# A change to a kernel

A Trainium2 kernel in raw Bass. Each change is traced through the code before it is run; then its result is given, and at the end why.

## The inputs

From the reference program:

~~~python
kernel_name = 'mk_conv_seq_d1_conv_nchw32_8a6eb4'
~~~

The reference program's inputs, by name, type and shape:

~~~text
x: float32 [8, 32, 512, 512]
L0_conv_w_yl: float32 [32, 32, 42, 42]
L0_conv_w_yh: float32 [32, 32, 3, 42, 42]
~~~

## The kernel

This version passes the check below. Lines that stand in the diff are not repeated here, as marked.

~~~python
from contextlib import ExitStack
import numpy as np
import concourse.bass as bass
from concourse import mybir
from concourse.alu_op_type import AluOpType as ALU
F32 = mybir.dt.float32
P = 128
BATCH, CHANNELS, SIZE = 8, 32, 512
IMAGES = BATCH * CHANNELS
ROW_RUN = SIZE // P
SEGS = SIZE // P
BANDS, COEFS = 2, 42
ROWS = BANDS * COEFS
NEAR, STEP3, TILE = 25, 16, 32
SLOTS = 8
TURNS = IMAGES // SLOTS
TURNS_BATCH = CHANNELS // SLOTS
GROUP = 4
# ... lines 19 to 31 stand in the diff
               -0.031582039318031156, 0.0005538422009938016, 0.004777257511010651, -0.00107730108499558])
TAPS = len(LO)
HI = LO[::-1] * np.where(np.arange(TAPS) % 2, -1.0, 1.0)
LEVELS = 4
def analysis(n, taps):
    out = (n + TAPS - 1) // 2
    pad = (2 * (out - 1) - n + TAPS) // 2
    m = np.zeros((out, n))
    for r in range(out):
        for k in range(TAPS):
            c = 2 * r + k - pad
            c = -1 - c if c < 0 else c
            c = 2 * n - 1 - c if c >= n else c
            m[r, c] += taps[k]
    return m
def synthesis(n, taps):
    m = np.zeros((2 * n + 2 - TAPS, n))
    for s in range(m.shape[0]):
        for r in range(n):
            k = s + TAPS - 2 - 2 * r
            if 0 <= k < TAPS:
                m[s, r] = taps[k]
    return m
def low(levels):
    a, s, sizes = np.eye(SIZE), np.eye(SIZE), [SIZE]
    for _ in range(levels):
        a = analysis(sizes[-1], LO) @ a
        s = s @ synthesis(a.shape[0], LO)[:sizes[-1]]
        sizes.append(a.shape[0])
    return a, s, sizes[-1]
A3H, A4, A3W = 0, 128, 464
SW, SH, EYE, NEG = 592, 1104, 1616, 1744
CONSTS = NEG + 32
def constants():
    a, s, n = low(LEVELS - 1)
    last = np.concatenate([analysis(n, t) for t in (LO, HI)])
    back = np.concatenate([s @ synthesis(COEFS, t)[:n] for t in (LO, HI)], axis=1)
    c = np.zeros((P, CONSTS))
    for g in range(SEGS):
        part = slice(TILE * g, TILE * g + TILE)
        near = slice(STEP3 * g, STEP3 * g + NEAR)
        for r in range(ROW_RUN):
            at = A3H + TILE * r
            c[part, at:at + NEAR] = a[near, P * g + r:P * g + P:ROW_RUN].T
        for m in range(GROUP):
            turned = TILE * ((g + m) % SEGS)
            c[turned:turned + NEAR, A4 + ROWS * m:A4 + ROWS * (m + 1)] = last[:, near].T
        at = A3W + TILE * g
        c[:, at:at + NEAR] = a[near, P * g:P * g + P].T
    c[:ROWS, SW:SW + SIZE] = back.T
    for r in range(ROW_RUN):
        c[:ROWS, SH + P * r:SH + P * r + P] = back[r::ROW_RUN].T
# ... lines 84 to 92 stand in the diff
        def sb(name, shape):
            return ctx.enter_context(nc.sbuf_tensor(name, shape, F32))
        def sem(name):
            return ctx.enter_context(nc.semaphore(name))
        def sems(name, n):
# ... lines 98 to 128 stand in the diff
        x_loaded = sems("x_loaded", SLOTS)
        h_done = sems("h_done", HALVES)
        h_begun = sem("h_begun")
        h_copied = sem("h_copied")
        t_done = sem("t_done")
        t_copied = sem("t_copied")
        w_done = sem("w_done")
        w_copied = sem("w_copied")
        c_done = sem("c_done")
# ... lines 138 to 149 stand in the diff
        picked = sems("picked", 2)
        s_done = sems("s_done", 2)
        s_copied = sems("s_copied", 2)
        o_done = sems("o_done", 2)
        added = sems("added", 2)
        x_stored = sems("x_stored", SLOTS)
        early_loaded = sems("early_loaded", EARLY)
        early_stored = sem("early_stored")
# ... lines 158 to 166 stand in the diff
            for c in range(SLOTS):
                sp.dma_start(x_sb[:, c], x_rows[c]).then_inc(x_loaded[c], 16)
            with sp.Fori(1, TURNS) as t:
                for c in range(SLOTS):
# ... lines 171 to 206 stand in the diff
            def refill(c, t, first):
                sp.wait_ge(x_stored[c], 16 * (t - (c < EARLY)))
                sp.dma_start(x_sb[:, c], x_rows[first + c]).then_inc(x_loaded[c], 16)
            def after_first(c):
                if 2 <= c < 2 + EARLY:
                    refill(c - 2, 2, IMAGES - 3 * SLOTS)
                elif c >= 2:
                    refill(c - 2, 1, IMAGES - 2 * SLOTS)
            def after_second(c):
                if c < 2:
                    refill(c + SLOTS - 2, 1, IMAGES - 2 * SLOTS)
                elif c >= 2 + EARLY:
                    refill(c - 2, 2, IMAGES - 3 * SLOTS)
            for c in range(0, SLOTS, 2):
                store(c, 0, IMAGES - SLOTS)
                store(c + 1, 0, IMAGES - SLOTS)
                after_first(c)
                after_first(c + 1)
            for c in range(0, SLOTS, 2):
                for d in (c, c + 1):
                    if d < EARLY:
                        sp.wait_ge(added[1], SLOTS + d + 2)
                        sp.dma_start(out_rows[IMAGES - 2 * SLOTS + d], early[d]).then_inc(early_stored, 16)
                    else:
                        store(d, 1, IMAGES - 2 * SLOTS)
                after_second(c)
                after_second(c + 1)
            with sp.Fori(2, TURNS - 1) as t:
                first = t * -SLOTS + (IMAGES - SLOTS)
                after = t * -SLOTS + (IMAGES - 2 * SLOTS)
                for c in range(0, SLOTS, 2):
                    store(c, t, first)
                    store(c + 1, t, first)
                    for d in (c, c + 1):
                        if d < 2:
                            refill(d + SLOTS - 2, t, first)
                        else:
                            refill(d - 2, t + 1, after)
            for c in range(0, SLOTS, 2):
                store(c, TURNS - 1, 0)
                store(c + 1, TURNS - 1, 0)
                for d in (c, c + 1):
                    if d < 2:
                        refill(d + SLOTS - 2, TURNS - 1, 0)
            sp.wait_ge(early_stored, 16 * EARLY)
            for c in range(SLOTS):
                sp.wait_ge(x_stored[c], 16 * (TURNS - (c < EARLY)))
# ... lines 254 to 261 stand in the diff
                for m in range(GROUP):
                    pe.wait_ge(x_loaded[GROUP * a + m], 16 * (t + 1))
                pe.wait_ge(h_copied, GROUP * n)
                pe.sem_inc(h_begun, 1)
                for r in range(ROW_RUN):
                    for g in range(SEGS):
                        part = slice(TILE * g, TILE * g + TILE)
                        for m in range(GROUP):
                            to = TILE * ((g + m) % SEGS)
                            last = nc.tensor.matmul(ps[to:to + TILE, m], const[part, A3H + TILE * r:A3H + TILE * r + TILE],
                                                    x_sb[part, GROUP * a + m, r], start=r == 0, stop=r == ROW_RUN - 1)
                last.then_inc(h_done[a], 1)
            def turn_stage(a, t, m):
                n = GROUP * (HALVES * t + a) + m
                pe.wait_ge(h_copied, n + 1)
                if m >= 2:
                    pe.wait_ge(t_copied, n - 1)
                else:
                    pe.wait_ge(t_copied, GROUP * (HALVES * t + a))
                for k in range(SEGS):
                    last = nc.tensor.matmul(ps[:, 4 + m % 2, ROWS * k:ROWS * k + ROWS], along_h[:, m, P * k:P * k + P],
                                            const[:, A4 + ROWS * m:A4 + ROWS * (m + 1)], start=True, stop=True)
                last.then_inc(t_done, 1)
            def w_stage(n, after=None):
                pe.wait_ge(t_copied, GROUP * n + GROUP)
                if after is not None:
                    pe.wait_ge(m_copied, STEPS * after + STEPS)
                for k in range(SEGS):
                    at = A3W + TILE * k
                    last = nc.tensor.matmul(ps[TILE * k:TILE * k + TILE, 6, 0:GROUP * ROWS], const[:, at:at + TILE],
                                            turned[:, k].rearrange("p m r -> p (m r)"), start=True, stop=True)
                last.then_inc(w_done, 1)
            def last_stage(n):
                pe.wait_ge(w_copied, n + 1)
                pe.wait_ge(c_copied, n)
                nc.tensor.matmul(ps[0:ROWS, 7, 0:GROUP * ROWS], const[:, A4:A4 + ROWS], third,
                                 start=True, stop=True).then_inc(c_done, 1)
            def channels_stage(v, b):
                if v == 0:
                    pe.wait_ge(c_copied, CHANNELS // GROUP * (b + 1))
# ... lines 302 to 308 stand in the diff
                last.then_inc(m_done, 1)
            def turn1(t, first=False, batch=None):
                for a in range(HALVES):
                    n = HALVES * t + a
                    h_stage(a, t)
                    before = not first or a > 0
                    if before:
                        w_stage(n - 1, after=batch if a else None)
                    turn_stage(a, t, 0)
                    if before:
                        last_stage(n - 1)
                    for m in range(1, GROUP):
                        turn_stage(a, t, m)
                        if batch is not None and a == 0:
                            channels_stage(2 * m - 2, batch)
                            channels_stage(2 * m - 1, batch)
            turn1(0, first=True)
            with pe.Fori(1, TURNS_BATCH) as t:
                turn1(t)
            with pe.Fori(1, BATCH) as b:
                turn1(TURNS_BATCH * b, batch=b - 1)
                with pe.Fori(1, TURNS_BATCH) as r:
                    turn1(TURNS_BATCH * b + r)
            w_stage(HALVES * TURNS - 1)
# ... lines 333 to 367 stand in the diff
                                            start=True, stop=True, is_transpose=True)
                last.then_inc(d_done, 1)
            def spread_stage(c, t):
                p, n = c % 2, SLOTS // 2 * t + c // 2
                pe.wait_ge(picked[p], n + 1)
                pe.wait_ge(s_copied[p], n + 1)
                nc.tensor.matmul(ps[0:ROWS, p], pick[:, p], const[:, SW:SW + SIZE],
                                 start=True, stop=True).then_inc(s_done[p], 1)
            def out_stage(c, t):
                p, n = c % 2, SLOTS * t + c
                pe.wait_ge(s_copied[p], SLOTS // 2 * t + c // 2 + 2)
                for half in range(2):
                    pe.wait_ge(added[half], n + 1)
                    for k in (2 * half, 2 * half + 1):
                        last = nc.tensor.matmul(ps[:, 2 + k], const[:, SH + P * k:SH + P * k + P], spread[:, p],
                                                start=True, stop=True)
                    last.then_inc(o_done[half], 1)
            def turn2(t, last=False, batch=None):
                for c in range(SLOTS):
                    if c < SLOTS - 1:
                        spread_stage(c + 1, t)
                    elif not last:
                        spread_stage(0, t + 1)
                    out_stage(c, t)
# ... lines 392 to 400 stand in the diff
                    turn2(TURNS_BATCH * k + r)
                turn2(TURNS_BATCH * k + TURNS_BATCH - 1, batch=k + 1)
            with pe.Fori(TURNS - TURNS_BATCH, TURNS - 1) as t:
                turn2(t)
            turn2(TURNS - 1, last=True)
# ... lines 406 to 414 stand in the diff
            def copy_c(n):
                i = (GROUP * n) & (CHANNELS - GROUP)
                act.wait_ge(c_done, n + 1)
                nc.scalar.copy(coef[0:ROWS, :, bass.ds(i, GROUP)],
                               ps[0:ROWS, 7, 0:GROUP * ROWS].rearrange("p (m r) -> p r m", m=GROUP),
                               ).then_inc(c_copied, 1)
# ... lines 421 to 427 stand in the diff
                for a in range(HALVES):
                    for m in range(GROUP):
                        copy_h(a, t, m)
                    if not first or a > 0:
                        copy_c(HALVES * t + a - 1)
                    if batch is not None and a == 0:
                        for v in range(STEPS):
                            copy_m(v, batch)
            turn1(0, first=True)
            with act.Fori(1, TURNS_BATCH) as t:
                turn1(t)
            with act.Fori(1, BATCH) as b:
                turn1(TURNS_BATCH * b, batch=b - 1)
                with act.Fori(1, TURNS_BATCH) as r:
                    turn1(TURNS_BATCH * b + r)
# ... lines 443 to 490 stand in the diff
                p, n = c % 2, SLOTS // 2 * t + c // 2
                act.wait_ge(s_done[p], n + 1)
                act.wait_ge(o_done[1], SLOTS * t + c)
                nc.scalar.copy(spread[0:ROWS, p], ps[0:ROWS, p]).then_inc(s_copied[p], 1)
            def turn2(t, last=False, batch=None):
                for c in range(SLOTS):
                    if batch is not None and 2 <= c <= 4:
                        copy_delta(2 * (c - 2), batch)
                        copy_delta(2 * (c - 2) + 1, batch)
                    if c < SLOTS - 2:
# ... lines 501 to 507 stand in the diff
                    elif not last:
                        copy_spread(0, t + 1)
# ... lines 510 to 518 stand in the diff
            with act.Fori(0, BATCH - 1) as k:
                with act.Fori(0, TURNS_BATCH - 1) as r:
                    turn2(TURNS_BATCH * k + r)
                turn2(TURNS_BATCH * k + TURNS_BATCH - 1, batch=k + 1)
            with act.Fori(TURNS - TURNS_BATCH, TURNS - 1) as t:
                turn2(t)
            turn2(TURNS - 1, last=True)
        @block.vector
        def _(dve):
            for a in range(2):
                dve.sem_inc(added[a], 1)
            nc.vector.memset(diag[:], 0.0).then_inc(diag_cleared, 1)
            def copy_turned(a, t, m):
                dve.wait_ge(t_done, GROUP * (HALVES * t + a) + m + 1)
                nc.vector.tensor_copy(turned[:, :, m], ps[:, 4 + m % 2, 0:SEGS * ROWS].rearrange("p (k r) -> p k r", k=SEGS),
                                      ).then_inc(t_copied, 1)
            def copy_w(n):
                dve.wait_ge(w_done, n + 1)
                nc.vector.tensor_copy(third, ps[:, 6, 0:GROUP * ROWS]).then_inc(w_copied, 1)
            def turn1(t, first=False):
                for a in range(HALVES):
                    if not first or a > 0:
                        copy_w(HALVES * t + a - 1)
                    for m in range(GROUP):
                        copy_turned(a, t, m)
            turn1(0, first=True)
# ... lines 545 to 571 stand in the diff
                    part = rows[:, 2 * half:2 * half + 2]
                    nc.vector.tensor_tensor(part, ps[:, 2 + 2 * half:4 + 2 * half], part,
                                            ALU.add).then_inc(added[half], 1)
            for c in range(SLOTS):
                add(c, 0, x_sb[:, c])
            for c in range(SLOTS):
                if c < EARLY:
                    dve.wait_ge(early_loaded[c], 16)
                    add(c, 1, early[c])
                else:
                    dve.wait_ge(x_loaded[c], 16 * (TURNS + 1))
                    add(c, 1, x_sb[:, c])
            with dve.Fori(2, TURNS) as t:
                for c in range(SLOTS):
                    dve.wait_ge(x_loaded[c], 16 * (TURNS + t - (c < EARLY)))
                    add(c, t, x_sb[:, c])
def kernel(x, L0_conv_w_yl, L0_conv_w_yh):
    import concourse.bacc as bacc
    from concourse.bass_utils import run_bass_kernel_spmd
    w = np.concatenate([np.asarray(L0_conv_w_yl)[:, :, None], np.asarray(L0_conv_w_yh)], axis=2)
    w = w.reshape(CHANNELS, CHANNELS, BANDS, BANDS, COEFS, COEFS)
    w = w.transpose(0, 1, 3, 4, 2, 5).reshape(CHANNELS, CHANNELS, LINES, Q, PARTS, U)
# ... lines 594 to 601 stand in the diff
    out = nc.dram_tensor("out", (BATCH, CHANNELS, SIZE, SIZE), F32, kind="ExternalOutput").ap()
    wavelet_mix_kernel(nc, *args, out)
    r = run_bass_kernel_spmd(nc, [arrays], core_ids=[0])
    return r.results[0]["out"]
~~~

## The check

Each version is built for the chip and then run in the instruction-level simulator with its race detector on. The run must end, and the outputs must be finite and agree with the reference within bounds. A version can fail by a data race, a semaphore race, a deadlock, NaN or inf, wrong values, a read of memory that it has not written, or a refusal by the build. The simulator fills memory that was never written with NaN and refuses most reads of bytes that still belong to an earlier tile. The race detector takes semaphore waits and drains, with what follows from them, as order. Queue order serves between TensorE's matmuls and transposes, except in the row-tile case below; on another engine it does not order a compute instruction's write after an earlier compute instruction's read, whatever the distance. It also counts as data races, when nothing orders them, two engines on one PSUM bank and 32-partition quadrant, reads included; two matmuls from different row tiles of one tiling mode into one bank and quadrant; and two Pool instructions in which different Q7 cores both read or both write the same 16 partitions, the cores being counted from each operand's start partition. A wait on an engine's compute instruction covers its earlier compute instructions. Most reads of SBUF or PSUM bytes last written under another tensor's name are refused, padding included.

## Change 1, to the kernel above

~~~diff
--- before.py
+++ after.py
@@ -19,13 +19,15 @@
 HALVES = SLOTS // GROUP
 Q = 4
 LINES = ROWS // Q
-STEPS = -(-LINES // 4)
 FULL = LINES // 4
+STEPS = FULL + 1
 U = 14
 PARTS = ROWS // U
-WBUFS = 3
+GROUP3 = PARTS // 2
 QB = Q * BATCH
 W_CHUNK = U * 4 * CHANNELS
+REST = (U, U // 2)
+REST_BANK = 4
 EARLY = 6
 LO = np.array([0.11154074335008017, 0.4946238903983854, 0.7511339080215775, 0.3152503517092432,
                -0.22626469396516913, -0.12976686756709563, 0.09750160558707936, 0.02752286553001629,
@@ -84,9 +86,11 @@
     c[:, EYE:EYE + P] = np.eye(P)
     c[:, NEG:NEG + 32] = -np.tile(np.eye(32), (4, 1))
     return c.astype(np.float32)
-def lines(v):
-    return 4 if v < FULL else LINES - 4 * FULL
-def wavelet_mix_kernel(nc, x, w_full, w_rest, consts, out):
+def lines(s):
+    return 4 if s else 1
+def first_row(s):
+    return 4 * Q * (s - 1) if s else 4 * Q * FULL
+def wavelet_mix_kernel(nc, x, w_full, w_left_in, consts, out):
     x_rows = x.rearrange("b i (p r) w -> (b i) p r w", r=ROW_RUN)
     out_rows = out.rearrange("b i (p r) w -> (b i) p r w", r=ROW_RUN)
     with ExitStack() as ctx:
@@ -98,31 +102,51 @@
             return [sem(f"{name}{i}") for i in range(n)]
         const = sb("const", [P, CONSTS])
         x_sb = sb("x_sb", [P, SLOTS, ROW_RUN, SIZE])
-        mix_sb = sb("mix_sb", [P, STEPS, BATCH, 4, ROWS])
+        mix_sb = sb("mix_sb", [P, STEPS, 4, ROWS, BATCH])
         pick = sb("pick", [P, 2, ROWS])
-        spread = sb("spread", [P, 2, SIZE])
+        now = sb("now", [P, 4, GROUP3 * U, BATCH])
+        assert 4 * GROUP3 * U * BATCH >= 2 * SIZE
+        first_stage = const[:, 0:Q * ROWS]
+        assert Q * ROWS <= SW
+        spread = now[:].rearrange("p l u b -> p (l u b)")[:, 0:2 * SIZE].rearrange("p (a w) -> p a w", a=2)
         IMAGE = ROW_RUN * SIZE
-        work = sb("work", [P, EARLY * IMAGE])
-        along_h = work[:, 0:GROUP * SIZE].rearrange("p (m w) -> p m w", m=GROUP)
-        at = GROUP * SIZE
+        RING = 2 * IMAGE + CHANNELS * ROWS
+        DIAG = RING + PARTS * W_CHUNK
+        WORK = DIAG + 2 * 4 * U * QB
+        work = sb("work", [P, WORK])
+        along_h = work[:, 0:IMAGE].rearrange("p (m w) -> p m w", m=GROUP)
+        at = IMAGE
         turned = work[:, at:at + SEGS * GROUP * ROWS].rearrange("p (k m r) -> p k m r", k=SEGS, m=GROUP)
         at += SEGS * GROUP * ROWS
         third = work[:, at:at + GROUP * ROWS]
-        at += GROUP * ROWS
-        coef = work[:, at:at + CHANNELS * ROWS].rearrange("p (r i) -> p r i", i=CHANNELS)
-        used = at + CHANNELS * ROWS
-        free = (EARLY * IMAGE - used) // IMAGE
-        early = work[:, :].rearrange("p (a r w) -> p a r w", a=EARLY, r=ROW_RUN)
-        early = [early[:, (e - free) % EARLY] for e in range(EARLY)]
-        both = sb("both", [P, WBUFS * W_CHUNK + 2 * 4 * U * QB])
-        w_sb = both[:, 0:WBUFS * W_CHUNK].rearrange("p (a n) -> p a n", a=WBUFS)
-        at = WBUFS * W_CHUNK
-        diag = both[:, at:at + 2 * 4 * U * QB].rearrange(
-            "p (a l u n) -> p a l u n", a=2, l=4, u=U)
-        delta = both[:, 0:2 * CHANNELS * ROWS].rearrange("p (a r) -> p a r", r=ROWS)
-        assert 2 * CHANNELS * ROWS <= at
-        stage = both[:, at:at + STEPS * Q * ROWS].rearrange("p (v r) -> p v r", v=STEPS)
+        assert at + GROUP * ROWS <= 2 * IMAGE
+        coef = work[:, 2 * IMAGE:RING].rearrange("p (r i) -> p r i", i=CHANNELS)
+        w_sb = work[:, RING:DIAG].rearrange("p (a n) -> p a n", a=PARTS)
+        w_left = work[:, RING + 4 * W_CHUNK:RING + 4 * W_CHUNK + ROWS * CHANNELS].rearrange(
+            "p (r o) -> p r o", o=CHANNELS)
+        assert ROWS * CHANNELS <= 2 * W_CHUNK
+        diag = work[:, DIAG:WORK].rearrange("p (a l u n) -> p a l u n", a=2, l=4, u=U)
+        early = [0, IMAGE] + [RING + IMAGE * e for e in range(EARLY - 2)]
+        early = [work[:, e:e + IMAGE].rearrange("p (r w) -> p r w", r=ROW_RUN) for e in early]
+        APART = -(-(RING + IMAGE * (EARLY - 2) - 2 * IMAGE) // ROWS)
+        at = 2 * IMAGE + (APART + CHANNELS) * ROWS
+        delta = work[:, 2 * IMAGE:at].rearrange("p (a r) -> p a r", r=ROWS)
+        assert at + STEPS * Q * ROWS <= WORK
+        stage = work[:, at:at + STEPS * Q * ROWS].rearrange("p (v r) -> p v r", v=STEPS)
         ps = ctx.enter_context(nc.psum_tensor("ps", [P, 8, 512], F32))
+        def diag_of(j):
+            return diag[:, j % 2, :, 0:REST[j] if j < 2 else U]
+        def lines_of(j):
+            if j < 2:
+                at = 4 * REST[0] * j
+                return mix_sb[:, 0, 0, at:at + 4 * REST[j]].rearrange("p (l u) b -> p l u b", l=4)
+            v, c = divmod(j - 2, PARTS)
+            return mix_sb[:, v + 1, :, U * c:U * c + U]
+        def left_of(j, l):
+            u = REST[j]
+            at = 4 * REST[0] * j + u * l
+            of = ps[32 * l:32 * l + 32, REST_BANK + j, 0:u * QB].rearrange("p (u q b) -> p q u b", q=Q, b=BATCH)
+            return mix_sb[0:CHANNELS, 0, :, at:at + u], of
         const_loaded = sem("const_loaded")
         cleared = sem("cleared")
         diag_cleared = sem("diag_cleared")
@@ -138,12 +162,17 @@
         c_copied = sem("c_copied")
         m_done = sem("m_done")
         m_copied = sem("m_copied")
-        w_loaded = sems("w_loaded", WBUFS)
+        left_loaded = sem("left_loaded")
+        w_loaded = sems("w_loaded", PARTS)
+        neg_begun = sem("neg_begun")
+        now_copied = sem("now_copied")
+        first_staged = sem("first_staged")
+        neg_done = sem("neg_done")
         low_built = sems("low_built", 2)
         high_built = sems("high_built", 2)
         mixed = sems("mixed", 2)
-        mixed_copied = sems("mixed_copied", 2)
-        first_staged = sem("first_staged")
+        mixed_copied = sem("mixed_copied")
+        left_copied = sem("left_copied")
         staged = sem("staged")
         d_done = sem("d_done")
         d_copied = sem("d_copied")
@@ -158,9 +187,8 @@
         block = ctx.enter_context(nc.Block())
         @block.gpsimd
         def _(pool):
-            nc.gpsimd.memset(mix_sb[:, FULL], 0.0).then_inc(cleared, 1)
+            nc.gpsimd.memset(mix_sb[:, 0], 0.0).then_inc(cleared, 1)
             nc.gpsimd.memset(pick[:], 0.0).then_inc(cleared, 1)
-            nc.gpsimd.memset(spread[:], 0.0).then_inc(cleared, 1)
         @block.sync
         def _(sp):
             sp.dma_start(const[:], consts).then_inc(const_loaded, 16)
@@ -171,36 +199,28 @@
                     if c % GROUP == 0:
                         sp.wait_ge(h_done[c // GROUP], t)
                     sp.dma_start(x_sb[:, c], x_rows[SLOTS * t + c]).then_inc(x_loaded[c], 16)
-            def load_w(c, v, weights):
-                sp.dma_start(w_sb[:, c % WBUFS, 0:weights.shape[-1]], weights).then_inc(w_loaded[c % WBUFS], 16)
-            def weights_used(c, v):
-                sp.wait_ge(mixed[c % 2], PARTS // 2 * v + c // 2 + 2)
+            def load_w(p):
+                sp.dma_start(w_sb[:, p % PARTS], w_full[p]).then_inc(w_loaded[p % PARTS], 16)
+            def pieces_mixed(j):
+                sp.wait_ge(mixed[j % 2], j // 2 + 1)
             def load_early(e):
                 sp.dma_start(early[e], x_rows[IMAGES - 2 * SLOTS + e]).then_inc(early_loaded[e], 16)
-            for c in range(WBUFS):
-                load_w(c, 0, w_full[c])
-            for e in range(free):
+            sp.dma_start(w_left, w_left_in).then_inc(left_loaded, 16)
+            for p in range(4):
+                load_w(p)
+            sp.wait_ge(t_done, TURNS * SLOTS)
+            load_early(0)
+            sp.wait_ge(c_done, TURNS * HALVES)
+            load_early(1)
+            for p in range(4, PARTS * FULL):
+                if p < PARTS:
+                    pieces_mixed(1)
+                else:
+                    pieces_mixed(p - PARTS + 2)
+                load_w(p)
+            for e in range(2, EARLY):
+                pieces_mixed(PARTS * (FULL - 1) + e - 1 + 2)
                 load_early(e)
-            for c in range(WBUFS, PARTS):
-                weights_used(c - WBUFS, 0)
-                load_w(c, 0, w_full[c])
-                sp.wait_ge(m_done, STEPS * BATCH)
-                load_early(free + c - WBUFS)
-            with sp.Fori(1, FULL) as v:
-                for c in range(PARTS):
-                    if c < WBUFS:
-                        weights_used(c + PARTS - WBUFS, v - 1)
-                    else:
-                        weights_used(c - WBUFS, v)
-                    load_w(c, v, w_full[PARTS * v + c])
-            for e in range(free + WBUFS, EARLY):
-                load_early(e)
-            for c in range(PARTS):
-                if c < WBUFS:
-                    weights_used(c + PARTS - WBUFS, FULL - 1)
-                else:
-                    weights_used(c - WBUFS, FULL)
-                load_w(c, FULL, w_rest[c])
             def store(c, t, first):
                 sp.wait_ge(added[1], SLOTS * t + c + 2)
                 sp.dma_start(out_rows[first + c], x_sb[:, c]).then_inc(x_stored[c], 16)
@@ -254,8 +274,8 @@
         @block.tensor
         def _(pe):
             for a in range(2):
-                pe.sem_inc(mixed[a], 1)
                 pe.sem_inc(o_done[a], 1)
+            pe.sem_inc(d_copied, 1)
             pe.wait_ge(const_loaded, 16)
             def h_stage(a, t):
                 n = HALVES * t + a
@@ -302,7 +322,7 @@
                 if v >= 2:
                     pe.wait_ge(m_copied, STEPS * b + v - 1)
                 for n in range(lines(v)):
-                    h = Q * (4 * v + n)
+                    h = first_row(v) + Q * n
                     last = nc.tensor.matmul(ps[:, 6 + v % 2, P * n:P * n + ROWS],
                                             coef[0:ROWS, h:h + Q].rearrange("p q i -> p (q i)"),
                                             const[0:ROWS, EYE:EYE + ROWS], start=True, stop=True, is_transpose=True)
@@ -333,35 +353,91 @@
             last_stage(HALVES * TURNS - 1)
             for v in range(STEPS):
                 channels_stage(v, BATCH - 1)
-            def mix(c, v, n):
-                a, wb = c % 2, c % WBUFS
-                w = w_sb[:, wb, 0:U * n * CHANNELS].rearrange("p (u l o) -> p u l o", u=U, l=n)
-                pe.wait_ge(low_built[a], PARTS // 2 * v + c // 2 + 1)
-                pe.wait_ge(high_built[a], PARTS // 2 * v + c // 2 + 1)
-                pe.wait_ge(mixed_copied[a], PARTS // 2 * v + c // 2 + 1)
-                for l in range(n):
-                    nc.tensor.matmul(ps[32 * l:32 * l + 32, a, 0:U * QB], const[:, NEG:NEG + CHANNELS],
-                                     diag[:, a, l].rearrange("p u n -> p (u n)"), start=True, stop=False)
-                pe.wait_ge(w_loaded[wb], 16 * (PARTS // WBUFS * v + c // WBUFS + 1))
-                for u in range(U):
-                    for l in range(n):
-                        last = nc.tensor.matmul(ps[32 * l:32 * l + 32, a, QB * u:QB * u + QB],
+            def take_away(g, i, n):
+                if i == 0:
+                    pe.wait_ge(now_copied, (n + 4) // 4 if type(n) is int else n)
+                else:
+                    pe.wait_ge(neg_done, n)
+                pe.sem_inc(neg_begun, 1)
+                for j in range(GROUP3):
+                    c, q = GROUP3 * g + j, (i + j) % Q
+                    part = slice(32 * q, 32 * q + 32)
+                    for l in range(4):
+                        to = ps[32 * l:32 * l + 32, c, 0:U * QB].rearrange("p (u q b) -> p q u b", q=Q, b=BATCH)
+                        last = nc.tensor.matmul(to[:, q], const[part, NEG:NEG + CHANNELS],
+                                                now[part, l, U * j:U * j + U], start=i == 0, stop=False)
+                last.then_inc(neg_done, 1)
+            def mix_left(j):
+                u_all = REST[j]
+                pe.wait_ge(low_built[j], 1)
+                pe.wait_ge(high_built[j], 1)
+                for l in range(4):
+                    nc.tensor.matmul(ps[32 * l:32 * l + 32, REST_BANK + j, 0:u_all * QB], const[:, NEG:NEG + CHANNELS],
+                                     diag_of(j)[:, l].rearrange("p u n -> p (u n)"), start=True, stop=False)
+                pe.wait_ge(left_loaded, 16)
+                for u in range(u_all):
+                    for l in range(4):
+                        last = nc.tensor.matmul(ps[32 * l:32 * l + 32, REST_BANK + j, QB * u:QB * u + QB],
+                                                w_left[:, 4 * REST[0] * j + u_all * l + u], diag[:, j, l, u],
+                                                start=False, stop=u == u_all - 1)
+                last.then_inc(mixed[j], 1)
+            def mix(c, v, columns):
+                a = c % 2
+                w = w_sb[:, c].rearrange("p (u l o) -> p u l o", u=U, l=4)
+                if columns.start == 0:
+                    pe.wait_ge(low_built[a], PARTS // 2 * v + c // 2 + 2)
+                    pe.wait_ge(high_built[a], PARTS // 2 * v + c // 2 + 2)
+                    pe.wait_ge(w_loaded[c], 16 * v + 16)
+                for u in columns:
+                    for l in range(4):
+                        last = nc.tensor.matmul(ps[32 * l:32 * l + 32, c, QB * u:QB * u + QB],
                                                 w[:, u, l], diag[:, a, l, u], start=False, stop=u == U - 1)
-                last.then_inc(mixed[a], 1)
+                if columns.stop == U:
+                    last.then_inc(mixed[a], 1)
+            def first_coefs(v):
+                pe.wait_ge(first_staged, v + 1)
+                pe.wait_ge(d_copied, v + 1)
+                for q in range(Q):
+                    last = nc.tensor.matmul(ps[0:ROWS, 6, P * q:P * q + P], first_stage[:, ROWS * q:ROWS * (q + 1)],
+                                            const[:, EYE:EYE + P], start=True, stop=True, is_transpose=True)
+                last.then_inc(d_done, 1)
+            early_half, late_half = range(0, U // 2), range(U // 2, U)
+            take_away(0, 0, 0)
+            take_away(0, 1, 1)
+            mix_left(0)
+            take_away(0, 2, 2)
+            mix_left(1)
+            take_away(0, 3, 3)
             with pe.Fori(0, FULL) as v:
-                for c in range(PARTS):
-                    mix(c, v, 4)
-            for c in range(PARTS):
-                mix(c, FULL, lines(FULL))
-            for a in range(2):
-                pe.wait_ge(mixed_copied[a], STEPS * PARTS // 2 + 1)
-            def coefs_stage(v, k, first=False):
-                if first:
-                    pe.wait_ge(first_staged, v + 1)
-                else:
-                    pe.wait_ge(staged, STEPS * (k - 1) + v + 1)
-                if v >= 2:
-                    pe.wait_ge(d_copied, STEPS * k + v - 1)
+                n = 8 * v + 4
+                mix(0, v, early_half)
+                pe.wait_ge(mixed_copied, 4 + PARTS * v)
+                pe.wait_ge(left_copied, 4)
+                take_away(1, 0, 2 * v + 2)
+                mix(0, v, late_half)
+                take_away(1, 1, n + 1)
+                mix(1, v, early_half)
+                take_away(1, 2, n + 2)
+                mix(1, v, late_half)
+                take_away(1, 3, n + 3)
+                mix(2, v, early_half)
+                mix(2, v, late_half)
+                first_coefs(v)
+                mix(3, v, early_half)
+                pe.wait_ge(mixed_copied, 4 + PARTS * v + GROUP3)
+                take_away(0, 0, 2 * v + 3)
+                mix(3, v, late_half)
+                take_away(0, 1, n + 5)
+                mix(4, v, early_half)
+                take_away(0, 2, n + 6)
+                mix(4, v, late_half)
+                take_away(0, 3, n + 7)
+                mix(5, v, early_half)
+                mix(5, v, late_half)
+            first_coefs(FULL)
+            def coefs_stage(v, k):
+                pe.wait_ge(staged, STEPS * (k - 1) + v + 1)
+                pe.wait_ge(d_copied, STEPS * k + v)
                 for q in range(Q):
                     last = nc.tensor.matmul(ps[0:ROWS, 6 + v % 2, P * q:P * q + P],
                                             stage[:, v, ROWS * q:ROWS * (q + 1)], const[:, EYE:EYE + P],
@@ -392,9 +468,8 @@
                     if batch is not None and 1 <= c <= 3:
                         coefs_stage(2 * (c - 1), batch)
                         coefs_stage(2 * (c - 1) + 1, batch)
-            for v in range(STEPS):
-                coefs_stage(v, 0, first=True)
-            pe.wait_ge(cleared, 3)
+            pe.wait_ge(cleared, 2)
+            pe.wait_ge(now_copied, 2 * FULL + 1)
             spread_stage(0, 0)
             with pe.Fori(0, BATCH - 1) as k:
                 with pe.Fori(0, TURNS_BATCH - 1) as r:
@@ -406,9 +481,8 @@
         @block.scalar
         def _(act):
             for a in range(2):
-                act.sem_inc(mixed_copied[a], 1)
                 act.sem_inc(s_copied[a], 1)
-            act.wait_ge(cleared, 3)
+            act.wait_ge(cleared, 2)
             def copy_h(a, t, m):
                 act.wait_ge(h_done[a], t + 1)
                 nc.scalar.copy(along_h[:, m], ps[:, m]).then_inc(h_copied, 1)
@@ -421,7 +495,7 @@
             def copy_m(v, b):
                 n = lines(v)
                 act.wait_ge(m_done, STEPS * b + v + 1)
-                nc.scalar.copy(mix_sb[:, v, b, 0:n],
+                nc.scalar.copy(mix_sb[:, v, 0:n, :, b],
                                ps[:, 6 + v % 2, 0:P * n].rearrange("p (l r) -> p l r", l=n)[:, :, 0:ROWS],
                                ).then_inc(m_copied, 1)
             def turn1(t, first=False, batch=None):
@@ -443,48 +517,61 @@
             copy_c(HALVES * TURNS - 1)
             for v in range(STEPS):
                 copy_m(v, BATCH - 1)
-            def build_high(c, v, n):
-                a = c % 2
-                act.wait_ge(mixed[a], PARTS // 2 * v + c // 2 + 1)
-                for q in range(Q - 1, Q):
-                    part = slice(32 * q, 32 * q + 32)
-                    src = mix_sb[part, v, :, 0:n, U * c:U * c + U].rearrange("p b l u -> p l u b")
-                    last = nc.scalar.copy(diag[part, a, 0:n, :, BATCH * q:BATCH * (q + 1)], src)
-                last.then_inc(high_built[a], 1)
-            def copy_mixed(c, v, n):
-                a = c % 2
-                act.wait_ge(mixed[a], PARTS // 2 * v + c // 2 + 2)
-                nc.scalar.copy(mix_sb[0:32 * n, v, :, :, U * c:U * c + U],
-                               ps[0:32 * n, a, 0:U * QB].rearrange("p (u q b) -> p b q u", q=Q, b=BATCH),
-                               ).then_inc(mixed_copied[a], 1)
+            def build_high(j):
+                a, part = j % 2, slice(32 * (Q - 1), 32 * Q)
+                if j >= 2:
+                    act.wait_ge(mixed[a], j // 2)
+                nc.scalar.copy(diag_of(j)[part, :, :, BATCH * (Q - 1):BATCH * Q], lines_of(j)[part]).then_inc(high_built[a], 1)
+            def copy_mixed(j):
+                act.wait_ge(mixed[j % 2], j // 2 + 1)
+                v, c = divmod(j - 2, PARTS)
+                nc.scalar.copy(mix_sb[:, v + 1, :, U * c:U * c + U],
+                               ps[:, c, 0:U * QB].rearrange("p (u q b) -> p q u b", q=Q, b=BATCH),
+                               ).then_inc(mixed_copied, 1)
+            def copy_left(j, l):
+                act.wait_ge(mixed[j], 1)
+                to, of = left_of(j, l)
+                nc.scalar.copy(to, of).then_inc(mixed_copied, 1)
+            def copy_delta(v, k):
+                n, h = lines(v), first_row(v)
+                bank = (6 + v % 2) if type(k) is not int else 6
+                act.wait_ge(d_done, STEPS * k + v + 1)
+                to = delta[0:ROWS, bass.ds(APART * (k & 1), CHANNELS), h:h + Q * n]
+                of = ps[0:ROWS, bank].rearrange("p (q l o) -> p o l q", q=Q, l=4)[:, :, 0:n]
+                nc.scalar.copy(to.rearrange("p o (l q) -> p o l q", q=Q), of).then_inc(d_copied, 1)
+            def copy_first(v):
+                act.wait_ge(mixed_copied, 4 + PARTS * v)
+                if v:
+                    act.wait_ge(d_done, v)
+                else:
+                    act.wait_ge(left_copied, 4)
+                nc.scalar.copy(first_stage[:].rearrange("p (q r) -> p q r", q=Q), mix_sb[:, v, :, :, BATCH - 1],
+                               ).then_inc(first_staged, 1)
             act.wait_ge(diag_cleared, 1)
-            act.wait_ge(m_copied, STEPS * BATCH)
-            build_high(0, 0, 4)
-            build_high(1, 0, 4)
-            with act.Fori(0, FULL - 1) as v:
-                for c in range(PARTS):
-                    copy_mixed(c, v, 4)
-                    build_high((c + 2) % PARTS, v + (c + 2) // PARTS, 4)
-            for c in range(PARTS):
-                copy_mixed(c, FULL - 1, 4)
-                after = FULL - 1 + (c + 2) // PARTS
-                build_high((c + 2) % PARTS, after, lines(after))
-            for c in range(PARTS):
-                copy_mixed(c, FULL, lines(FULL))
-                if c + 2 < PARTS:
-                    build_high(c + 2, FULL, lines(FULL))
+            act.wait_ge(m_copied, STEPS * (BATCH - 1) + 1)
+            build_high(0)
+            build_high(1)
+            for j in range(2):
+                for l in range(2):
+                    copy_left(j, l)
+                if j == 0:
+                    act.wait_ge(m_copied, STEPS * BATCH)
+                build_high(j + 2)
+            copy_first(0)
+            for j in range(2, 2 + PARTS * FULL):
+                copy_mixed(j)
+                if j + 2 < 2 + PARTS * FULL:
+                    build_high(j + 2)
+                if (j - 2) % PARTS == PARTS - 1:
+                    copy_first((j - 2) // PARTS + 1)
+                if (j - 2) % PARTS == 2:
+                    copy_delta((j - 2) // PARTS, 0)
             def copy_stage(v, k):
-                nc.scalar.copy(stage[:, v], mix_sb[:, v, BATCH - 1 - k].rearrange("p q r -> p (q r)"),
+                nc.scalar.copy(stage[:, v].rearrange("p (q r) -> p q r", q=Q), mix_sb[:, v, :, :, BATCH - 1 - k],
                                ).then_inc(staged, 1)
-            def copy_delta(v, k):
-                n, h = lines(v), 4 * Q * v
-                act.wait_ge(d_done, STEPS * k + v + 1)
-                to = delta[0:ROWS, bass.ds(CHANNELS * (k & 1), CHANNELS), h:h + Q * n]
-                of = ps[0:ROWS, 6 + v % 2].rearrange("p (q l o) -> p o l q", q=Q, l=4)[:, :, 0:n]
-                nc.scalar.copy(to.rearrange("p o (l q) -> p o l q", q=Q), of).then_inc(d_copied, 1)
             def pick_image(c, t):
                 p, n = c % 2, SLOTS // 2 * t + c // 2
-                o = CHANNELS * ((t >> 2) & 1) + CHANNELS - SLOTS - SLOTS * (t & 3) + c
+                o = APART * ((t >> 2) & 1) + CHANNELS - SLOTS - SLOTS * (t & 3) + c
                 act.wait_ge(s_done[p], n)
                 nc.scalar.copy(pick[0:ROWS, p], delta[0:ROWS, o]).then_inc(picked[p], 1)
             def copy_spread(c, t):
@@ -501,7 +588,7 @@
                         pick_image(c + 2, t)
                     elif not last:
                         if batch is not None and c == SLOTS - 2:
-                            act.wait_ge(d_copied, STEPS * (batch + 1))
+                            act.wait_ge(d_copied, STEPS * (batch + 1) + 1)
                         pick_image(c + 2 - SLOTS, t + 1)
                     if c < SLOTS - 1:
                         copy_spread(c + 1, t)
@@ -510,9 +597,9 @@
                     if batch is not None and c <= 2:
                         copy_stage(2 * c, batch)
                         copy_stage(2 * c + 1, batch)
-            for v in range(STEPS):
-                copy_delta(v, 0)
-            act.wait_ge(d_copied, STEPS)
+            copy_delta(FULL, 0)
+            act.wait_ge(d_copied, STEPS + 1)
+            act.wait_ge(now_copied, 2 * FULL + 1)
             pick_image(0, 0)
             pick_image(1, 0)
             copy_spread(0, 0)
@@ -545,27 +632,44 @@
             with dve.Fori(1, TURNS) as t:
                 turn1(t)
             copy_w(HALVES * TURNS - 1)
-            def build_low(c, v, n):
-                a = c % 2
-                dve.wait_ge(mixed[a], PARTS // 2 * v + c // 2 + 1)
+            def build_low(j):
+                a = j % 2
+                if j >= 2:
+                    dve.wait_ge(mixed[a], j // 2)
                 for q in range(Q - 1):
                     part = slice(32 * q, 32 * q + 32)
-                    src = mix_sb[part, v, :, 0:n, U * c:U * c + U].rearrange("p b l u -> p l u b")
-                    last = nc.vector.tensor_copy(diag[part, a, 0:n, :, BATCH * q:BATCH * (q + 1)], src)
+                    last = nc.vector.tensor_copy(diag_of(j)[part, :, :, BATCH * q:BATCH * (q + 1)], lines_of(j)[part])
                 last.then_inc(low_built[a], 1)
+            def copy_left(j, l):
+                dve.wait_ge(mixed[j], 1)
+                to, of = left_of(j, l)
+                nc.vector.tensor_copy(to, of).then_inc(left_copied, 1)
+            def copy_now(n):
+                if n:
+                    dve.wait_ge(neg_done, 4 * n)
+                at = GROUP3 * U * (n % 2)
+                nc.vector.tensor_copy(now[:], mix_sb[:, n // 2 + 1, :, at:at + GROUP3 * U]).then_inc(now_copied, 1)
             dve.wait_ge(diag_cleared, 1)
-            with dve.Fori(0, FULL) as v:
-                dve.wait_ge(m_copied, STEPS * (BATCH - 1) + v + 1)
-                for c in range(PARTS):
-                    build_low(c, v, 4)
+            dve.wait_ge(m_copied, STEPS * (BATCH - 1) + 1)
+            build_low(0)
+            build_low(1)
             dve.wait_ge(m_copied, STEPS * BATCH)
-            for c in range(PARTS):
-                build_low(c, FULL, lines(FULL))
-            for a in range(2):
-                dve.wait_ge(mixed_copied[a], STEPS * PARTS // 2 + 1)
-            for v in range(STEPS):
-                nc.vector.tensor_copy(stage[:, v], mix_sb[:, v, BATCH - 1].rearrange("p q r -> p (q r)"),
-                                      ).then_inc(first_staged, 1)
+            copy_now(0)
+            for j in range(2):
+                for l in range(2, 4):
+                    copy_left(j, l)
+                build_low(j + 2)
+                if j == 0:
+                    copy_now(1)
+            for j in range(4, 2 + PARTS * FULL):
+                v, c = divmod(j - 2, PARTS)
+                if c == 1:
+                    copy_now(2 * v + 1)
+                if c == 4 and v + 1 < FULL:
+                    copy_now(2 * v + 2)
+                build_low(j)
+            dve.wait_ge(neg_done, 8 * FULL)
+            nc.vector.memset(spread, 0.0).then_inc(now_copied, 1)
             def add(c, t, rows):
                 for half in range(2):
                     dve.wait_ge(o_done[half], SLOTS * t + c + 2)
@@ -594,8 +698,8 @@
     w = w.transpose(2, 4, 3, 0, 5, 1)
     full = w[:4 * FULL].reshape(FULL, 4, PARTS, P, U, CHANNELS).transpose(0, 2, 3, 4, 1, 5)
     full = np.ascontiguousarray(full.reshape(FULL * PARTS, P, U * 4 * CHANNELS))
-    rest = np.ascontiguousarray(w[4 * FULL].reshape(PARTS, P, U * CHANNELS))
-    arrays = {"x": np.ascontiguousarray(x), "w_full": full, "w_rest": rest, "consts": constants()}
+    left = w[4 * FULL].transpose(1, 2, 0, 3, 4).reshape(P, ROWS * CHANNELS)
+    arrays = {"x": np.ascontiguousarray(x), "w_full": full, "w_left": np.ascontiguousarray(left), "consts": constants()}
     nc = bacc.Bacc("TRN2", target_bir_lowering=False, num_devices=1,
                    dynamic_dma_scratch_size=1024)
     args = [nc.dram_tensor(k, a.shape, F32, kind="ExternalInput").ap() for k, a in arrays.items()]
~~~

### Trace

1. Hunks, in order.
   - Constants: FULL=5, STEPS=6, GROUP3=3, REST=(14,7), W_CHUNK=1792.
   - `lines`/`first_row`: step 0 becomes leftover line 20, steps 1 to 5 the full ones.
   - Buffers: `mix_sb` relaid out, `now` new with `spread` inside it, `first_stage` inside `const`, the views of `both` moved into `work`.
   - Helpers `diag_of`, `lines_of`, `left_of`; semaphores `left_loaded`, six `w_loaded`, `neg_*`, `now_copied`, `left_copied`, one `mixed_copied`.
   - Pool: two memsets. SP: new weight ring and early loads.
   - PE: `take_away` (banks 0-5), `mix_left` (4, 5), split `mix`, `first_coefs` (bank 6), `d_copied` pre-increment.
   - ACT and DVE: rebuilt mixing phase. Host: `w_left`.

2. Space. Floats per partition: const 1776, x_sb 16384, mix_sb 6·4·84·8=16128, pick 168, now 1344. For work, RING=4096+2688=6784, DIAG=17536 and WORK=21120. The sum is 56920 floats, or 227680 bytes. 224 KiB is 229376; less the 1024 of `dynamic_dma_scratch_size` leaves 228352. It fits by 672 bytes, unless something unseen is reserved.

3. Layout of `work`. Phase 1 uses 0..3728, and coef 4096..6784. early[0], early[1] are 0..4096; the other four are 6784..14976. APART=ceil(10880/84)=130, so delta half 0 is 4096..6784 and half 1 is 15016..17704. Stage is 17704..19720. No early buffer meets delta or stage. All views carry one name.

4. SP loads. `load_early(0)` overwrites `along_h` after t_done 256 = 32·8, its last reader. `load_early(1)` overwrites turned and third after c_done 64, the last `last_stage`. `w_left` lies in slots 4 and 5 (2688 ≤ 3584); p=4 waits for `pieces_mixed(1)`, so mixed[1]≥1, after both `mix_left` calls. p=6 waits for j=2: mixed[0]≥2, the first `mix(0)`. p=29 waits for j=25. Early 2 (6784..8832, slots 0 and 1) waits for j=27, piece 25; early 5 (12928..14976, slots 3 and 4) waits for j=30, piece 28. Each closes.

5. Leftover line. `channels_stage(0)` uses rows 80 to 83 and `copy_m` writes `mix_sb[:,0,0]`; Pool zeroed the other lines, and ACT waits `cleared` 2. Build waits of 6·7+1=43 cover step 0 of the last batch. The host order (Q,i,PARTS,U,o) gives row index 14·part+u, which matches `4*REST[0]*j + u_all*l + u`: 0..55, then 56..83. `left_of` puts channel o on partitions 0:32 with q as second dimension, as copy_mixed does for l=0. ACT takes quadrants 0 and 1 of banks 4 and 5, DVE 2 and 3. The Trainium skill says different quadrants of one bank run clean. Does `copy_left(0)` hit bytes that `build_low(1)` reads? Rows 0..55 against 56..83: disjoint. Its own rows were read by `build_low(0)`, ordered through low_built, PE and mixed[0].

6. `take_away` flags. At i=0 `start` clears bank c on each quadrant and writes only columns of q=j; i=1..3 write the other q with clear bits, hence overwrite. Every column is written before `mix` accumulates. This fits the PSUM page's zero-region rule. K=32 with q changing per i means different row tiles into one bank and quadrant: `pe.wait_ge(neg_done, n)` stands between. Counts before the loop: 1, 2, 3. In trip v, n=8v+4: after take_away(1,0) the count is 8v+5 = n+1; after take_away(0,0) it is 8v+9 = n+5. Inside one call each j has its own bank. The K=128 matmuls that follow are another tiling mode, outside the check's stated row-tile case.

7. Bank release. take_away(1,·) writes banks 3-5 after mixed_copied 4+6v and left_copied 4. take_away(0,·) writes 0-2 after 4+6v+3, covering c=0..2. At v=0 banks 0-2 follow now_copied 1, set after m_copied 48, which follows every `copy_h`.

8. `now`. copy_now(n) waits neg_done 4n, so group n-1 was read. take_away(1,0) waits 2v+2 and (0,0) waits 2v+3, matching copy_now(2v+1) and (2v+2). Last trip: v=4 waits now_copied 11, yet copy_now(10) is never issued. Is that a deadlock? DVE does ten copies, then `dve.wait_ge(neg_done, 8 * FULL)` and the memset as eleventh increment. neg_done after take_away(1,3) at v=4 is 4+32+4=40. The memset runs, the wait passes, and a harmless extra subtraction reads finite data into free banks 0-2. `copy_spread` overwrites `spread` only after s_done, behind those reads.

9. Progress on DVE. j=6 runs copy_now(2), needing neg_done 8: PE reaches it with pieces j=2, 3, both built. j=9 runs copy_now(3), needing 12: PE needs pieces through c=4 (j=6), built. j=12 needs 16 and PE needs j=9, built. The pattern repeats. For `mix`, low_built ≥ 3v+c//2+2 equals j//2+1 for j=2+6v+c.

10. Progress on ACT. `copy_delta(v)` at c=2 waits for first_coefs(v), which follows mix(2,v) and needs first_staged v+1 (end of the previous trip) and d_copied v+1 (copy_delta(v-1) plus the pre-increment). mix(3) needs build_high at c=3, issued at c=1. `copy_first(v+1)` waits d_done v+1, so its buffer was read. It overwrites const 0..335, below SW=592, and phase 2 reads nothing there.

11. Same-engine hazards. copy_mixed(j) overwrites what build_high(j), build_low(j) and copy_now read; all precede mixed through PE. Diag rewrites wait mixed[a] ≥ j//2. ACT reading its own copies has `mixed_copied` 4+6v, and DVE's share `left_copied` 4. Stage and delta half 1 overwrite diag and weights only in phase 2, after PE finished them.

12. `coefs_stage` wait 6k+v means 6k+v-1 copies, two back, correct for alternating banks. First batch k=1, v=0: first_coefs(5) also used bank 6, and six copies are needed while the wait guarantees five. Closed elsewhere: PE has passed `picked`, which ACT raises after `act.wait_ge(d_copied, STEPS + 1)`. copy_delta chooses bank 6 for int k and 6+v%2 for the register batch, matching the writers. Later pick waits 6(batch+1)+1 include the pre-increment. That PE increment precedes every ACT one through d_done.

13. Forecast: no fault was found. The riskiest access is the last trip's take_away(0,0) on `now`, closed by the memset's `.then_inc(now_copied, 1)`. Remaining doubts are the 672-byte margin and the mixed K=32/K=128 accumulation. The version is expected to pass.

Verdict before the run: it passes the check (chance of passing: 80 in 100).

### Result

The version deadlocked.

~~~text
DeadlockException: Deadlock detected!
simulate(): machine quiescent with 21 timeline(s) still parked — deadlock:
  core 0 I-1904: parked on SemWait { wait: SyncWait { sync_type: semaphore, id: 131, ant_name: Some("now_copied"), wait_mode: sem_ge_reg, wait_value: None, wait_reg: Some("PE_tmp_1901") }, receive_overhead_ns: 12 }
  core 0 I-196: parked on SemWait { wait: SyncWait { sync_type: semaphore, id: 139, ant_name: Some("mixed1"), wait_mode: sem_ge_imm, wait_value: Some(15), wait_reg: None }, receive_overhead_ns: 0 }
  core 0 I-3041: parked on SemWait { wait: SyncWait { sync_type: semaphore, id: 139, ant_name: Some("mixed1"), wait_mode: sem_ge_imm, wait_value: Some(15), wait_reg: None }, receive_overhead_ns: 8 }
  core 0 I-4000: parked on SemWait { wait: SyncWait { sync_type: semaphore, id: 139, ant_name: Some("mixed1"), wait_mode: sem_ge_imm, wait_value: Some(15), wait_reg: None }, receive_overhead_ns: 7 }
[cut]
~~~

## Trying a fix

PE is parked on `now_copied`; ACT, DVE and likely SP are parked on `mixed1` at least 15. `copy_now` runs ten times, so the eleventh increment comes only from the memset of `spread`. In the last trip, v=4, `take_away(0, 0, 2 * v + 3)` needs that eleventh. DVE first has to finish `build_low(31)`, which waits for mixed[1] at 31 // 2 = 15, the increment of `mix(3, 4)`. Its late half stands behind the same `take_away` in PE's queue, so the two wait in a circle. Trace step 8 assumed that DVE reaches the memset. The set-off is that memset placed after the whole loop. A repair can supply count 11 before DVE waits for `mix(3, 4)`. The c == 4 slot, where earlier trips call `copy_now(2 * v + 2)`, does so without peeling PE's loop.

~~~diff
--- before.py
+++ after.py
@@ -668,7 +668,8 @@
                 if c == 4 and v + 1 < FULL:
                     copy_now(2 * v + 2)
+                elif c == 4:
+                    dve.wait_ge(neg_done, 8 * FULL)
+                    nc.vector.memset(spread, 0.0).then_inc(now_copied, 1)
                 build_low(j)
-            dve.wait_ge(neg_done, 8 * FULL)
-            nc.vector.memset(spread, 0.0).then_inc(now_copied, 1)
             def add(c, t, rows):
                 for half in range(2):
~~~

At j=30 DVE waits for `neg_done` 40, which `take_away(1, 3)` of trip 4 reaches using only pieces up to j=27, all built. The memset then gives count 11 before `build_low(30)` and `build_low(31)`. Count 40 also means that the tenth group's reads of `now` are over. The extra subtraction reads zeros and finite leftovers into released banks. No space changes. The risk left is a fault in the last phase, or a race that the deadlock hid. Chance of passing: 82 in 100.

The patched version stopped with an error in the simulator.

~~~text
RuntimeError: I-2125: start=True matmul into ps clears the has_written bits of its PSUM bank on partitions 0-95 while an accumulation group is still open there (no stop=True yet): that group's next start=False matmul would overwrite its partial sums instead of accumulating
~~~

### A second try, on top of the first

The first fault is gone: PE passes the last trip, and a fault that the deadlock hid shows. I-2125 is a start=True matmul on partitions 0-95 while a group is open. Eighty-four output rows round up to three quadrants, and by order it is likely `spread_stage(0, 0)` into bank 0. In trip v=4 the four `take_away(0, ...)` calls open groups in banks 0-2 with `stop=False`, and only `mix` of a following trip would close them. None follows. Trace step 8 called this extra subtraction harmless. A repair can leave it out of the last trip, by peeling that trip from the loop; closing groups with no use would keep dead work. With an integer v, `take_away(1, 0, 2 * v + 2)` would wait for (10 + 4) // 4 = 3 instead of 10, so that wait takes n directly and the first call passes 1.

~~~diff
--- before.py
+++ after.py
@@ -356,5 +356,5 @@
             def take_away(g, i, n):
                 if i == 0:
-                    pe.wait_ge(now_copied, (n + 4) // 4 if type(n) is int else n)
+                    pe.wait_ge(now_copied, n)
                 else:
                     pe.wait_ge(neg_done, n)
@@ -403,5 +403,5 @@
                 last.then_inc(d_done, 1)
             early_half, late_half = range(0, U // 2), range(U // 2, U)
-            take_away(0, 0, 0)
+            take_away(0, 0, 1)
             take_away(0, 1, 1)
             mix_left(0)
@@ -409,5 +409,5 @@
             mix_left(1)
             take_away(0, 3, 3)
-            with pe.Fori(0, FULL) as v:
+            def trip(v, last=False):
                 n = 8 * v + 4
                 mix(0, v, early_half)
@@ -425,14 +425,21 @@
                 first_coefs(v)
                 mix(3, v, early_half)
-                pe.wait_ge(mixed_copied, 4 + PARTS * v + GROUP3)
-                take_away(0, 0, 2 * v + 3)
+                if not last:
+                    pe.wait_ge(mixed_copied, 4 + PARTS * v + GROUP3)
+                    take_away(0, 0, 2 * v + 3)
                 mix(3, v, late_half)
-                take_away(0, 1, n + 5)
+                if not last:
+                    take_away(0, 1, n + 5)
                 mix(4, v, early_half)
-                take_away(0, 2, n + 6)
+                if not last:
+                    take_away(0, 2, n + 6)
                 mix(4, v, late_half)
-                take_away(0, 3, n + 7)
+                if not last:
+                    take_away(0, 3, n + 7)
                 mix(5, v, early_half)
                 mix(5, v, late_half)
+            with pe.Fori(0, FULL - 1) as v:
+                trip(v)
+            trip(FULL - 1, last=True)
             first_coefs(FULL)
             def coefs_stage(v, k):
~~~

Banks 0-2 now end with the last trip's `mix`, whose `stop` closed them in earlier trips too. `neg_done` ends at 40, the count that the memset waits for, and `now_copied` still reaches 11 for the waits ahead of `spread_stage`. `first_coefs(FULL)` waits for `first_staged` 6, which follows the last `copy_mixed`, so the dropped bank wait is covered. The new risk is the integer trip's waits, recounted above; beyond it lies the last phase, not yet run. Chance of passing: 84 in 100.

The patched version passed the check.

The pass confirms that both faults are gone; the patched version was not run on a chip. It cures the circular wait, and peeling the last trip removes the subtraction that left groups open. It gives up nothing of the change: that subtraction fed no later `mix`. With the subtraction gone, PE asks for count 11 only ahead of `spread_stage`, so by the printed waits the peeled trip would break the circle even with the memset after the loop. No run tested the peeled trip without the moved memset, nor tested alone the direct `now_copied` wait or the reliance on `first_coefs(FULL)` for bank release. The first forecast missed that released banks can still hold open groups.

## Why change 1 failed

Two rules decide the case. Both queues run in order, so an increment that stands behind a wait cannot serve what that wait depends on. For matmuls called as in this kernel, the simulator refuses a `start=True` matmul that clears a bank and quadrants where a group opened with `stop=False` is not yet closed.

Before the change, PE's `mix` waited only for the builds and weights of its own piece and for the copy of the piece two before it, and its accumulation ended in `stop=u == U - 1`, so no group was left open for a following trip to close.

The first fault would hang a chip too, since these are plain semaphore waits. The second is a refusal by the simulator. By the Trainium skill's PSUM page, `start=True` clears only the bits, which spoils a group that still accumulates. Here no later matmul accumulates onto the extra subtraction, so on that rule it would not have changed the output.

The trace in hindsight. Step 8 asked the right question and closed it falsely. It quoted `dve.wait_ge(neg_done, 8 * FULL)`, found neg_done 40 and wrote "The memset runs". It assumed that DVE reaches that line once its ten copies are made, without first passing `build_low(27)` to `build_low(31)`, the last of which waits for `mix(3, 4)`.

Step 9 tested j=6, 9 and 12 and ended with "The pattern repeats". The last trip is where it breaks: in the other trips the wait for 2v+3 is met by `copy_now(2 * v + 2)` at c == 4, which `if c == 4 and v + 1 < FULL` skips for v=4. Step 13 then named this very access as closed by the increment.

Step 8 also called the extra subtraction harmless, because its data are finite and its banks free. Step 6 looked at who opens each group, and neither step asked who closes it. `stop=False` in `take_away` and the order of PE's loop were both printed.

To carry over. Where a software-pipelined loop skips its last prefetch and a line after the loop supplies the missing increment, list every wait the producer must pass before that line and check each against what the consumer issues before its own wait, in the last trip. Then check that whatever the consumer opens in that trip is also closed.
